# A change to a kernel

A Trainium2 kernel in Tile. Each change is traced through the code before it is run; then its result is given, and at the end why.

## The inputs

The reference program's inputs, by name, type and shape:

~~~text
x: float32 [8, 512, 512]
ctx_1024: float32 [8, 77, 512]
L0_xattn_Wq: float32 [512, 512]
L0_xattn_bq: float32 [512]
L0_xattn_Wk: float32 [512, 512]
L0_xattn_bk: float32 [512]
L0_xattn_Wv: float32 [512, 512]
L0_xattn_bv: float32 [512]
L0_xattn_Wo: float32 [512, 512]
L0_xattn_bo: float32 [512]
L0_ffn_ln1_weight: float32 [512]
L0_ffn_ln1_bias: float32 [512]
L0_ffn_ln2_weight: float32 [512]
L0_ffn_ln2_bias: float32 [512]
L0_ffn_qkv_weight: float32 [768, 512]
L0_ffn_proj_weight: float32 [512, 512]
L0_ffn_router_weight: float32 [512, 8]
L0_ffn_moe_w1: float32 [8, 512, 1024]
L0_ffn_moe_w2: float32 [8, 1024, 512]
~~~

## The kernel

This version passes the check below.

~~~python
from contextlib import ExitStack
import concourse.bass as bass
import concourse.tile as tile
from concourse import mybir
from concourse._compat import with_exitstack
from concourse.masks import make_identity
F32 = mybir.dt.float32
FR = mybir.dt.float32r
I32 = mybir.dt.int32
AF = mybir.ActivationFunctionType
ALU = mybir.AluOpType
AX = mybir.AxisListType
PSUM = bass.MemoryType.PSUM
DRAM = bass.MemoryType.DRAM
P = 128
D = 512
C = D // P
S = 8
L = 512
NB = L // P
NT = S * NB
SK = 77
HPC = 4
HK = HPC * SK
KCH = 103
KOFF = (0, 103, 205)
G = 4
QKV = 768
QH = QKV // 2
LATE = 32
SOON = 2
E = 8
F = 1024
FC = F // P
CAP = 1280
J = CAP // P
EPS = 1e-5
SCALE = 32.0 ** -0.5
NEG = -1.0e30
ZW = D + E
@with_exitstack
def xattn_moe_kernel(
    ctx: ExitStack,
    tc: tile.TileContext,
    x, ctxT, Wq, bq, Wk, bk, Wv, bv, Wo, bo,
    ln1w, ln1b, ln2w, ln2b, qkvT, projT, router, w1, w2, out,
):
    nc = tc.nc
    v, act, gp, pe = nc.vector, nc.scalar, nc.gpsimd, nc.tensor
    const = ctx.enter_context(tc.tile_pool(name="const", bufs=1))
    dram = ctx.enter_context(tc.tile_pool(name="dram", bufs=1, space=DRAM))
    zbuf = dram.tile([S * L, ZW], F32, name="zbuf")
    xbbuf = dram.tile([S * L, D], F32, name="xbbuf")
    obuf = dram.tile([S, P, C, 2, L], F32, name="obuf")
    vbuf = dram.tile([S, SK, 2, D], F32, name="vbuf")
    ident = const.tile([P, P], F32, name="ident")
    make_identity(nc, ident)
    ones_f = const.tile([P, P], F32, name="ones_f")
    gp.memset(ones_f, 1.0)
    ones = const.tile([P, P], FR, name="ones")
    v.tensor_copy(ones, ones_f)
    before_f = const.tile([P, P], F32, name="before_f")
    gp.affine_select(
        out=before_f, in_=ones_f, pattern=[[1, P]], compare_op=ALU.is_gt, fill=0.0,
        base=0, channel_multiplier=-1,
    )
    before = const.tile([P, P], FR, name="before")
    v.tensor_copy(before, before_f)
    mhalf = const.tile([P, 2, NB], F32, name="mhalf")
    gp.memset(mhalf, -0.5)
    vecs = []
    def vec(ap, name):
        t = const.tile([P, C], F32, name=name)
        vecs.append((t, ap))
        return t
    bq_s, bk_s = vec(bq, "bq_s"), vec(bk, "bk_s")
    l1w, l1b = vec(ln1w, "l1w"), vec(ln1b, "l1b")
    l2w, l2b = vec(ln2w, "l2w"), vec(ln2b, "l2b")
    gidx = const.tile([P, E * J], I32, name="gidx")
    sidx = const.tile([P, E * J], I32, name="sidx")
    cnt = const.tile([P, E], I32, name="cnt")
    def passes(out, hi_l, lo_l, hi_r, lo_r, first, last, pin=False):
        ins = pe.matmul(out, hi_l, hi_r, start=first, stop=False)
        if pin:
            tc.keep_in_program_order(ins)
        pe.matmul(out, hi_l, lo_r, start=False, stop=False)
        pe.matmul(out, lo_l, hi_r, start=False, stop=last)
    def split(hi, lo, src, hi_eng, lo_eng):
        (hi_eng.copy if hi_eng is act else hi_eng.tensor_copy)(hi, src)
        lo_eng.tensor_tensor(lo, src, hi, ALU.subtract)
    def minus_mean_r(pool, mv, r):
        t = pool.tile(list(r.shape), F32, name="nmr")
        gp.tensor_tensor(t, mv[:, :, 0:1].rearrange("p t o -> p (t o)"), r, ALU.mult)
        gp.tensor_scalar(t, t, -1.0, None, ALU.mult)
        return t
    def load_weight(raws, hi, lo, w, n, tag="raw"):
        for c in range(C):
            raw = raws.tile([P, QKV], F32, name="raw", tag=tag)
            nc.sync.dma_start(out=raw[:, 0:n], in_=w[c * P : (c + 1) * P, :])
            split(hi[:, c, :], lo[:, c, :], raw[:, 0:n], act, v)
    with ExitStack() as st1:
        px = st1.enter_context(tc.tile_pool(name="a_x", bufs=2))
        pxt = st1.enter_context(tc.tile_pool(name="a_xt", bufs=2))
        pwq = st1.enter_context(tc.tile_pool(name="a_wq", bufs=1))
        pkt = st1.enter_context(tc.tile_pool(name="a_kt", bufs=1))
        pd0 = st1.enter_context(tc.tile_pool(name="a_d0", bufs=1))
        wts = st1.enter_context(tc.tile_pool(name="a_w", bufs=1))
        ps_t = st1.enter_context(tc.tile_pool(name="a_ps_t", bufs=2, space=PSUM))
        wq_h = pwq.tile([P, C, D], FR, name="wq_h")
        wq_l = pwq.tile([P, C, D], FR, name="wq_l")
        identr = wts.tile([P, P], FR, name="identr")
        v.tensor_copy(identr, ident)
        cmask_f = wts.tile([P, HPC, SK], F32, name="cmask_f")
        gp.memset(cmask_f, 0.0)
        gp.affine_select(
            out=cmask_f, in_=cmask_f, pattern=[[0, HPC], [-1, SK]], compare_op=ALU.is_ge,
            fill=NEG, base=0, channel_multiplier=1,
        )
        cmask = wts.tile([P, HK], FR, name="cmask")
        v.tensor_copy(cmask, cmask_f.rearrange("p j k -> p (j k)"))
        bo_s = pkt.tile([P, D], F32, name="bo_s")
        kT = pkt.tile([P, C, S * SK], F32, name="kT")
        kdiag = [
            p.tile([P, 2, C, HPC, SK], FR, name=f"kdiag{i}") for i, p in enumerate((pd0, wts))
        ]
        vdiag = [
            p.tile([KCH, 2, 3, C, P], FR, name=f"vdiag{i}") for i, p in enumerate((pd0, wts))
        ]
        for t in kdiag:
            gp.memset(t.bitcast(F32), 0.0)
        for t in vdiag:
            gp.memset(t.bitcast(F32), 0.0)
        xs, xTs, qs, pTs, scs = {}, {}, {}, {}, {}
        def load_x(s):
            x4 = px.tile([P, NB, D], F32, name="x4")
            nc.sync.dma_start(
                out=x4, in_=x[s * L : (s + 1) * L, :].rearrange("(t p) d -> p t d", p=P)
            )
            xs[s] = [x4]
        def stats_x(s, t):
            if t == 0:
                xs[s].append(px.tile([P, NB, 2], F32, name="mv"))
            st = px.tile([P, 6], F32, name="st")
            v.bn_stats(st, xs[s][0][:, t, :])
            v.bn_aggr(xs[s][1][:, t, :], st)
        def norm_x(s):
            mv = xs[s].pop()
            r = px.tile([P, NB], F32, name="r")
            gp.tensor_scalar(r, mv[:, :, 1:2].rearrange("p t o -> p (t o)"), EPS, None, ALU.add)
            gp.tensor_tensor(r, r, mhalf[:, 0, :], ALU.pow)
            xs[s] += [r, minus_mean_r(px, mv, r)]
            xTs[s] = pxt.tile([P, 2, C, L], FR, name="xT")
        def transpose_x(s, t):
            x4, r, nmr = xs[s]
            xn = px.tile([P, D], F32, name="xn")
            gp.tensor_scalar(
                xn, x4[:, t, :], r[:, t : t + 1], nmr[:, t : t + 1], ALU.mult, ALU.add
            )
            tps = ps_t.tile([P, C, P], F32, name="tp")
            for c in range(C):
                pe.transpose(tps[:, c, :], xn[:, c * P : (c + 1) * P], ident)
            ts = slice(t * P, (t + 1) * P)
            split(xTs[s][:, 0, :, ts], xTs[s][:, 1, :, ts], tps, act, v)
            gp.tensor_tensor(x4[:, t, :], x4[:, t, :], bo_s, ALU.add)
            if t == NB - 1:
                nc.sync.dma_start(
                    out=xbbuf[s * L : (s + 1) * L, :].rearrange("(t p) d -> p t d", p=P), in_=x4
                )
        with ExitStack() as st0:
            kp = st0.enter_context(tc.tile_pool(name="k_w", bufs=1))
            kr = st0.enter_context(tc.tile_pool(name="k_r", bufs=4))
            kv2 = st0.enter_context(tc.tile_pool(name="k_v", bufs=2))
            ps_k = st0.enter_context(tc.tile_pool(name="k_ps", bufs=2, space=PSUM))
            ps_v = st0.enter_context(tc.tile_pool(name="k_psv", bufs=2, space=PSUM))
            wk_h = kp.tile([P, C, D], FR, name="wk_h")
            wk_l = kp.tile([P, C, D], FR, name="wk_l")
            ct_h = kp.tile([P, C, S * SK], FR, name="ct_h")
            ct_l = kp.tile([P, C, S * SK], FR, name="ct_l")
            wv_h = kp.tile([P, C, D], FR, name="wv_h")
            wv_l = kp.tile([P, C, D], FR, name="wv_l")
            def take(hi, lo, src, n, c):
                raw = kr.tile([P, S * SK], F32, name="raw")
                nc.sync.dma_start(out=raw[:, 0:n], in_=src[c * P : (c + 1) * P, :])
                split(hi[:, c, :], lo[:, c, :], raw[:, 0:n], act, v)
            for c in range(C):
                take(ct_h, ct_l, ctxT, S * SK, c)
                take(wk_h, wk_l, Wk, D, c)
            for c in range(C):
                take(wv_h, wv_l, Wv, D, c)
            for t, ap in vecs:
                nc.sync.dma_start(out=t, in_=ap)
            bv_s = kp.tile([P, D], F32, name="bv_s")
            nc.sync.dma_start(out=bv_s, in_=bv.partition_broadcast(P))
            nc.sync.dma_start(out=bo_s, in_=bo.partition_broadcast(P))
            load_x(0)
            for c in range(C):
                take(wq_h, wq_l, Wq, D, c)
            load_x(1)
            for m2 in range(C // 2):
                ms = (2 * m2, 2 * m2 + 1)
                kps = {m: ps_k.tile([P, 2, 512], F32, name="kps") for m in ms}
                for c in range(C):
                    for m in ms:
                        ws = slice(m * P, (m + 1) * P)
                        for h in range(2):
                            cols = slice(h * HK, (h + 1) * HK)
                            passes(
                                kps[m][:, h, 0:HK], wk_h[:, c, ws], wk_l[:, c, ws],
                                ct_h[:, c, cols], ct_l[:, c, cols], c == 0, c == C - 1,
                            )
                for m in ms:
                    act.activation(
                        kT[:, m, :].rearrange("p (h n) -> p h n", h=2), kps[m][:, :, 0:HK],
                        AF.Identity, bias=bk_s[:, m : m + 1],
                    )
            for s in range(S):
                vps = ps_v.tile([SK, D], F32, name="vps")
                ks = slice(s * SK, (s + 1) * SK)
                for c in range(C):
                    passes(
                        vps, ct_h[:, c, ks], ct_l[:, c, ks], wv_h[:, c, :], wv_l[:, c, :],
                        c == 0, c == C - 1,
                    )
                raw = kr.tile([P, S * SK], F32, name="raw")
                vf = raw[:SK, 0:D]
                v.tensor_tensor(vf, vps, bv_s[:SK, :], ALU.add)
                vr = kv2.tile([SK, 2, D], FR, name="vr")
                split(vr[:, 0, :], vr[:, 1, :], vf, act, gp)
                nc.sync.dma_start(out=vbuf[s], in_=vr.bitcast(F32))
        p5, p4, p2, p3 = (
            st1.enter_context(tc.tile_pool(name=f"a_{n}", bufs=n, reuse_waits="tile"))
            for n in (5, 4, 2, 3)
        )
        ps_s = st1.enter_context(tc.tile_pool(name="a_ps_s", bufs=2, space=PSUM, reuse_waits="tile"))
        ps_m = st1.enter_context(tc.tile_pool(name="a_ps_m", bufs=2, space=PSUM, reuse_waits="tile"))
        def keys(s, j):
            kd = kdiag[s % 2]
            rows = slice(32 * j, 32 * j + 32)
            split(
                kd[rows, 0, :, j, :], kd[rows, 1, :, j, :],
                kT[rows, :, s * SK : (s + 1) * SK], act, gp,
            )
        def values(s):
            vd = vdiag[s % 2]
            for i in range(3):
                for j in range(HPC):
                    own = max(KOFF[i], i * KCH)
                    a, b = max(own, j * SK), min(KOFF[i] + KCH, (j + 1) * SK)
                    if a < b:
                        for hl in range(2):
                            nc.sync.dma_start(
                                out=vd[a - KOFF[i] : b - KOFF[i], hl, i, :, 32 * j : 32 * j + 32]
                                .bitcast(F32),
                                in_=vbuf[s, a - j * SK : b - j * SK, hl, :].rearrange(
                                    "k (c d) -> k c d", c=C
                                )[:, :, 32 * j : 32 * j + 32],
                            )
        def queries(s, m):
            qps = ps_m.tile([P, L], F32, name="mm")
            ws = slice(m * P, (m + 1) * P)
            for c in range(C):
                passes(
                    qps, wq_h[:, c, ws], wq_l[:, c, ws], xTs[s][:, 0, c, :], xTs[s][:, 1, c, :],
                    c == 0, c == C - 1,
                )
            q = p5.tile([P, 2, L], FR, name="q")
            act.activation(q[:, 0, :], qps, AF.Identity, bias=bq_s[:, m : m + 1])
            v.scalar_tensor_tensor(
                q[:, 1, :], qps, bq_s[:, m : m + 1], q[:, 0, :], ALU.add, ALU.subtract
            )
            qs[s, m] = q
        def scores(s, c, tp):
            q, kd = qs[s, c], kdiag[s % 2]
            kc = [kd[:, hl, c, :, :].rearrange("p j k -> p (j k)") for hl in range(2)]
            sps = ps_s.tile([P, 2, 512], F32, name="sps")
            for k in range(2):
                t = 2 * tp + k
                ts = slice(t * P, (t + 1) * P)
                if t == 0:
                    pe.matmul(sps[:, k, 0:HK], identr, cmask, start=True, stop=False)
                passes(sps[:, k, 0:HK], q[:, 0, ts], q[:, 1, ts], kc[0], kc[1], t > 0, True)
            sv = sps[:, :, 0:HK].rearrange("p k (j n) -> p k j n", n=SK)
            mx = p3.tile([P, 2, HPC], F32, name="mx")
            v.tensor_reduce(mx, sv, AX.X, ALU.max)
            gp.tensor_scalar(mx, mx, -SCALE, None, ALU.mult)
            sc = p4.tile([P, 2, HPC, SK], F32, name="sc")
            sm = p4.tile([P, 2, HPC], F32, name="sm")
            for k in range(2):
                for j in range(HPC):
                    act.activation(
                        sc[:, k, j, :], sps[:, k, j * SK : (j + 1) * SK], AF.Exp,
                        bias=mx[:, k, j : j + 1], scale=SCALE,
                        accum_out=sm[:, k, j : j + 1] if tp else None,
                    )
            scs[s, c, tp] = sc, sm
        def normalise_p(s, c, tp):
            sc, sm = scs[s, c, tp]
            if tp == 0:
                v.tensor_reduce(sm, sc, AX.X, ALU.add)
            v.reciprocal(sm, sm)
            gp.tensor_tensor(
                sc, sc, sm.unsqueeze(3).to_broadcast([P, 2, HPC, SK]), ALU.mult
            )
        def transpose_p(s, c, tp):
            if tp == 0:
                pTs[s, c] = p2.tile([KCH, 2, 3, L], FR, name="pT")
            pT, sc = pTs[s, c], scs.pop((s, c, tp))[0]
            for k in range(2):
                t = 2 * tp + k
                scf = sc[:, k, :, :].rearrange("p j n -> p (j n)")
                tps = ps_t.tile([P, C, P], F32, name="tp")
                for i in range(3):
                    pe.transpose(tps[:KCH, i, :], scf[:, KOFF[i] : KOFF[i] + KCH], ident)
                ts = slice(t * P, (t + 1) * P)
                split(pT[:, 0, :, ts], pT[:, 1, :, ts], tps[:KCH, 0:3, :], act, v)
        def attend(s, c):
            pT, vd = pTs.pop((s, c)), vdiag[s % 2]
            ops = ps_m.tile([P, L], F32, name="mm")
            for i in range(3):
                passes(
                    ops, vd[:, 0, i, c, :], vd[:, 1, i, c, :], pT[:, 0, i, :], pT[:, 1, i, :],
                    i == 0, i == 2,
                )
            o = p3.tile([P, 2, L], FR, name="o")
            split(o[:, 0, :], o[:, 1, :], ops, act, v)
            nc.sync.dma_start(out=obuf[s, :, c, :, :], in_=o.bitcast(F32))
        def unit(h):
            return h // 8, h // 2 % 4, h % 2
        H = S * C * 2
        for h in range(-14, H + 3):
            if 0 <= h < H:
                scores(*unit(h))
            if 0 <= h - 1 < H:
                normalise_p(*unit(h - 1))
            if 0 <= h - 2 < H:
                transpose_p(*unit(h - 2))
            if 0 <= h - 3 < H and h % 2 == 0:
                attend(*unit(h - 3)[:2])
            for s in range(S):
                d = h - 8 * s
                if d == -14 and s > 1:
                    load_x(s)
                if -12 <= d < -8:
                    stats_x(s, d + 12)
                if d == -9:
                    norm_x(s)
                if -8 <= d < -4:
                    transpose_x(s, d + 8)
                if -6 <= d < -2:
                    keys(s, d + 6)
                if d == -3:
                    values(s)
                if d in (-4, -2, 0, 2):
                    queries(s, d // 2 + 2)
    with ExitStack() as st2:
        def pool(name, bufs, **kw):
            return st2.enter_context(
                tc.tile_pool(name=name, bufs=bufs, reuse_waits="tile", **kw)
            )
        p4 = pool("b_4", 4)
        pwo = pool("b_wo", 1)
        pwqkv = pool("b_wqkv", 1)
        pot = pool("b_ot", 2)
        pz = pool("b_z", 2)
        psm = pool("b_sm", 2)
        pres = pool("b_res", 10)
        pq = pool("b_q", 3)
        pkv = pool("b_kv", 2)
        p3 = pool("b_3", 3)
        wp = pool("b_w", 1)
        p1 = pool("b_1", 1)
        p2 = pool("b_2", 2)
        phid = pool("b_hid", 9)
        ps_t = pool("b_ps_t", 2, space=PSUM)
        ps_m = pool("b_ps_m", 4, space=PSUM)
        ps_r = pool("b_ps_r", 1, space=PSUM)
        ps_i = pool("b_ps_i", 1, space=PSUM)
        wo_h = pwo.tile([P, C, D], FR, name="wo_h")
        wo_l = pwo.tile([P, C, D], FR, name="wo_l")
        load_weight(p4, wo_h, wo_l, Wo, D, "pr")
        def in_columns(b):
            t = pz.tile([P, D], F32, name="z").rearrange("p (c n) -> p c n", c=C)
            v.tensor_copy(t, b.unsqueeze(2).to_broadcast([P, C, P]))
            return t
        bc = in_columns(l1b)
        wqkv_h = pwqkv.tile([P, C, QKV], FR, name="wqkv_h")
        wqkv_l = pwqkv.tile([P, C, QKV], FR, name="wqkv_l")
        bps = [ps_m.tile([P, D], F32, name="mm") for _ in range(2)]
        for c in range(C):
            raw = p4.tile([P, QKV], F32, name="raw", tag="pr")
            nc.sync.dma_start(out=raw, in_=qkvT[c * P : (c + 1) * P, :])
            act.activation(wqkv_h[:, c, :], raw, AF.Copy, scale=l1w[:, c : c + 1])
            v.scalar_tensor_tensor(
                wqkv_l[:, c, :], raw, l1w[:, c : c + 1], wqkv_h[:, c, :], ALU.mult, ALU.subtract
            )
            for h in range(2):
                pe.matmul(
                    bps[h][:, 0:QH], bc[:, c, :], raw[:, h * QH : (h + 1) * QH],
                    start=(c == 0), stop=(c == C - 1),
                )
        qb = pwqkv.tile([64, 2, QH], FR, name="qb")
        gp.memset(qb.bitcast(F32), 0.0)
        for h in range(2):
            hi = p4.tile([P, QH], FR, name="hi", tag="pr")
            v.tensor_copy(hi[0:64, :], bps[h][0:64, 0:QH])
            v.tensor_copy(qb[0:1, h, :], bps[h][0:1, 0:QH])
            v.tensor_tensor(qb[32:33, h, :], bps[h][32:33, 0:QH], hi[32:33, :], ALU.subtract)
        taken = wp.tile([P, E], FR, name="taken")
        gp.memset(taken.bitcast(F32), 0.0)
        idps = ps_i.tile([P, E * J], F32, name="idps")
        wpr_h = wp.tile([P, C, D], FR, name="wpr_h")
        wpr_l = wp.tile([P, C, D], FR, name="wpr_l")
        wrt = wp.tile([P, C, E], F32, name="wrt")
        rb = wp.tile([P, E], F32, name="rb")
        lsb = wp.tile([P, S, NB, E], F32, name="lsb")
        tok1 = wp.tile([P, S, NB], F32, name="tok1")
        first = wp.tile([P, NB, E], F32, name="first")
        ebase = wp.tile([P, NB, E], F32, name="ebase")
        col = wp.tile([P, P], F32, name="col")
        def prepare_later_steps():
            load_weight(p4, wpr_h, wpr_l, projT, D, "pr")
            nc.sync.dma_start(out=wrt, in_=router.rearrange("(c p) d -> p c d", p=P))
            bps = ps_r.tile([P, NB, E], F32, name="lps")
            bc = in_columns(l2b)
            for c in range(C):
                pe.matmul(
                    bps[:, 0, :], bc[:, c, :], wrt[:, c, :], start=(c == 0), stop=(c == C - 1)
                )
            v.tensor_copy(rb, bps[:, 0, :])
            for c in range(C):
                v.tensor_scalar(wrt[:, c, :], wrt[:, c, :], l2w[:, c : c + 1], None, ALU.mult)
            tok_i = wp.tile([P, S, NB], I32, name="tok_i")
            gp.iota(tok_i, pattern=[[L, S], [P, NB]], base=1, channel_multiplier=1)
            v.tensor_copy(tok1, tok_i)
            int8s = wp.tile([P, NB, E], I32, name="int8s")
            gp.iota(int8s, pattern=[[0, NB], [-1, E]], base=E, channel_multiplier=0)
            v.tensor_copy(first, int8s)
            v.tensor_scalar(ebase, first, -float(CAP), float(E * CAP), ALU.mult, ALU.add)
            col_i = wp.tile([P, P], I32, name="col_i")
            gp.iota(col_i, pattern=[[1, P]], base=0, channel_multiplier=0)
            v.tensor_copy(col, col_i)
        def transposed(src):
            tps = ps_t.tile([P, C, P], F32, name="tp")
            for c in range(C):
                ins = pe.transpose(tps[:, c, :], src[:, c * P : (c + 1) * P], ident)
                if c == 0:
                    tc.keep_in_program_order(ins)
            return tps
        HS = S // 2
        tiles = [(s, 0) for s in range(HS)]
        for t in range(NB - 1):
            for s in range(HS):
                tiles += [(HS + s, t), (s, t + 1)]
        tiles += [(HS + s, NB - 1) for s in range(HS)]
        def late(k):
            return LATE <= k
        kvs = {}
        ress, hids, zs, qs, scs, aos, z2s, mvs, rs = ({} for _ in range(9))
        def add_stats(key, k, ps, dst):
            if k % 2 == 0:
                mvs[key, k // 2] = psm.tile([P, 2, 2], F32, name=f"mv{key}")
            mv = mvs[key, k // 2][:, k % 2, :]
            if not late(k):
                v.scalar_tensor_tensor(
                    dst, ps, 1.0, dst, ALU.mult, ALU.add, accum_out=mv[:, 0:1]
                )
            else:
                pe.matmul(ps, ident, dst, start=False, stop=True)
                act.activation(dst, ps, AF.Copy, accum_out=mv[:, 0:1])
            v.tensor_scalar(mv[:, 0:1], mv[:, 0:1], -1.0 / D, None, ALU.mult)
            act.activation(ps, dst, AF.Square, bias=mv[:, 0:1], accum_out=mv[:, 1:2])
        def load(k):
            s, t = tiles[k]
            r0 = s * L + t * P
            res = pres.tile([P, D], F32, name="res")
            nc.sync.dma_start(out=res, in_=xbbuf[r0 : r0 + P, :])
            oT = pot.tile([P, C, 2, P], FR, name="oT")
            nc.sync.dma_start(out=oT.bitcast(F32), in_=obuf[s, :, :, :, t * P : (t + 1) * P])
            ress[k] = res, oT
        def cross_out(k):
            res, oT = ress[k]
            wps = ps_m.tile([P, D], F32, name="mm")
            for c in range(C):
                passes(
                    wps, oT[:, c, 0, :], oT[:, c, 1, :], wo_h[:, c, :], wo_l[:, c, :],
                    c == 0, c == C - 1 and not late(k), c == 0,
                )
            add_stats(1, k, wps, res)
        def norm1(u):
            mv = mvs.pop((1, u))
            var = mv[:, :, 1:2].rearrange("p t o -> p (t o)")
            r = psm.tile([P, 2, 2], F32, name="r")
            gp.tensor_scalar(r[:, 0, :], var, 1.0 / D, EPS, ALU.mult, ALU.add)
            gp.tensor_scalar(r[:, 1, :], var, (1.0 + EPS) / D, EPS * EPS, ALU.mult, ALU.add)
            gp.tensor_tensor(r, r, mhalf[:, :, 0:2], ALU.pow)
            nmr = psm.tile([P, 2, 2], F32, name="nmr1")
            mean = mv[:, :, 0:1].rearrange("p t o -> p o t")
            gp.tensor_tensor(nmr, r, mean.to_broadcast([P, 2, 2]), ALU.mult)
            rs[1, u] = r, nmr
        def norm_z(k):
            r, nmr = rs[1, k // 2]
            u = k % 2
            hid = phid.tile([P, D], F32, name="hid")
            z = pz.tile([P, D], F32, name="z")
            for i, dst in ((1, z), (0, hid)):
                act.activation(
                    dst, ress[k][0], AF.Identity, bias=nmr[:, i, u : u + 1],
                    scale=r[:, i, u : u + 1],
                )
            hids[k] = hid
            zs[k] = z
        def turn_z(k):
            hl = pz.tile([P, 2, C, P], FR, name="zThl")
            split(hl[:, 0], hl[:, 1], transposed(zs.pop(k)), act, v)
            zs[k] = hl
        def queries(k):
            s, t = tiles[k]
            hl = zs.pop(k)
            if s == 0:
                kvs[t] = pkv.tile([P, S, G, 64], F32, name="kv")
            q = pq.tile([P, G, 32, HPC], F32, name="q")
            for h in range(2):
                qps = ps_m.tile([P, D], F32, name="mm")
                cols = slice(h * QH, (h + 1) * QH)
                ins = pe.matmul(qps[:, 0:QH], ones[0:64, :], qb[:, h, :], start=True, stop=False)
                tc.keep_in_program_order(ins)
                for c in range(C):
                    passes(
                        qps[:, 0:QH], hl[:, 0, c, :], hl[:, 1, c, :],
                        wqkv_h[:, c, cols], wqkv_l[:, c, cols], False, c == C - 1,
                    )
                qv = qps[:, 0:QH].rearrange("p (g x) -> p g x", g=2)
                gs = slice(2 * h, 2 * h + 2)
                act.copy(
                    q[:, gs].rearrange("p g d j -> p g j d"),
                    qv[:, :, 0:128].rearrange("p g (j d) -> p g j d", d=32),
                )
                act.copy(kvs[t][:, s, gs, :], qv[:, :, 128:192])
            qs[k] = q
        def scores(k):
            s, t = tiles[k]
            n = s + 1
            q = qs.pop(k)
            sc = p3.tile([P, G, S, HPC], F32, name="sc")
            for g in range(G):
                pr = p4.tile([P, S, 32, HPC], F32, name="pr")
                gp.tensor_tensor(
                    pr[:, 0:n],
                    q[:, g].unsqueeze(1).to_broadcast([P, n, 32, HPC]),
                    kvs[t][:, 0:n, g, 0:32].unsqueeze(3).to_broadcast([P, n, 32, HPC]),
                    ALU.mult,
                )
                v.tensor_reduce(
                    sc[:, g, 0:n, :], pr[:, 0:n].rearrange("p n d j -> p n j d"), AX.X, ALU.add
                )
            scv = sc[:, :, 0:n, :]
            by_key = scv.rearrange("p g n j -> p g j n")
            mx = p2.tile([P, G, HPC], F32, name="mx")
            v.tensor_reduce(mx, by_key, AX.X, ALU.max)
            v.tensor_tensor(scv, scv, mx.unsqueeze(2).to_broadcast([P, G, n, HPC]), ALU.subtract)
            act.activation(scv, scv, AF.Exp, scale=SCALE)
            sm = p2.tile([P, G, HPC], F32, name="sm")
            v.tensor_reduce(sm, by_key, AX.X, ALU.add)
            v.reciprocal(sm, sm)
            v.tensor_tensor(scv, scv, sm.unsqueeze(2).to_broadcast([P, G, n, HPC]), ALU.mult)
            scs[k] = sc
        def attend(k):
            s, t = tiles[k]
            n = s + 1
            sc = scs.pop(k)
            ao = p2.tile([P, G, HPC, 32], F32, name="ao")
            for g in range(G):
                pr = p4.tile([P, S, HPC, 32], F32, name="pr")
                (v if g == 3 and n > 5 else gp).tensor_tensor(
                    pr[:, 0:n],
                    kvs[t][:, 0:n, g, 32:64].unsqueeze(2).to_broadcast([P, n, HPC, 32]),
                    sc[:, g, 0:n, :].unsqueeze(3).to_broadcast([P, n, HPC, 32]),
                    ALU.mult,
                )
                v.tensor_reduce(
                    ao[:, g], pr[:, 0:n].rearrange("p n j d -> p j d n"), AX.X, ALU.add
                )
            aos[k] = ao
        def turn_ao(k):
            ao = aos.pop(k)
            tps = ps_t.tile([P, C, P], F32, name="tp")
            for g in range(G):
                ins = pe.transpose(tps[:, g, :], ao[:, g].rearrange("p j d -> p (j d)"), ident)
                if g == 0:
                    tc.keep_in_program_order(ins)
            aT = p2.tile([P, 2, C, P], FR, name="aT")
            split(aT[:, 0], aT[:, 1], tps, act, v)
            aos[k] = aT
        def self_out(k):
            aT, hid, res = aos.pop(k), hids[k], ress.pop(k)[0]
            hps = ps_m.tile([P, D], F32, name="mm")
            for c in range(C):
                passes(
                    hps, aT[:, 0, c, :], aT[:, 1, c, :], wpr_h[:, c, :], wpr_l[:, c, :],
                    c == 0, c == C - 1 and not late(k), c == 0,
                )
            add_stats(2, k, hps, hid)
            gp.tensor_tensor(res, res, hid, ALU.add)
            s, t = tiles[k]
            r0 = s * L + t * P
            nc.sync.dma_start(out=out[r0 : r0 + P, :], in_=res)
        def norm2(u):
            mv = mvs.pop((2, u))
            r = psm.tile([P, 2], F32, name="r2")
            gp.tensor_scalar(
                r, mv[:, :, 1:2].rearrange("p t o -> p (t o)"), 1.0 / D, EPS, ALU.mult, ALU.add
            )
            gp.tensor_tensor(r, r, mhalf[:, 0, 0:2], ALU.pow)
            nmr = psm.tile([P, 2], F32, name="nmr2")
            gp.tensor_tensor(nmr, r, mv[:, :, 0:1].rearrange("p t o -> p (t o)"), ALU.mult)
            rs[2, u] = r, nmr
        def norm_z2(k):
            s, t = tiles[k]
            r, nmr = rs[2, k // 2]
            u = k % 2
            z = p2.tile([P, D], F32, name="z2")
            act.activation(
                z, hids.pop(k), AF.Identity, bias=nmr[:, u : u + 1], scale=r[:, u : u + 1]
            )
            r0 = s * L + t * P
            nc.sync.dma_start(out=zbuf[r0 : r0 + P, 0:D], in_=z)
            z2s[k] = z
        def turn_z2(k):
            zT = p2.tile([P, C, P], F32, name="zT")
            act.copy(zT, transposed(z2s.pop(k)))
            z2s[k] = zT
        def logits(k):
            s, t = tiles[k]
            zT = z2s.pop(k)
            lps = ps_r.tile([P, E], F32, name="lps")
            for c in range(C):
                ins = pe.matmul(
                    lps, zT[:, c, :], wrt[:, c, :], start=(c == 0), stop=(c == C - 1)
                )
                if c == 0:
                    tc.keep_in_program_order(ins)
            v.tensor_tensor(lsb[:, s, t, :], lps, rb, ALU.add)
        routed = {}
        def small(name, *shape):
            return p2.tile([P, NB, *shape], F32, name=name)
        def over_e(a):
            return a.unsqueeze(2).to_broadcast([P, NB, E])
        def route(s):
            lps = lsb[:, s]
            lg = small("lg", E)
            lmax = small("lmax")
            v.tensor_reduce(lmax, lps, AX.X, ALU.max)
            v.tensor_tensor(lg, lps, over_e(lmax), ALU.subtract)
            v.tensor_scalar(lg, lg, -104.0, None, ALU.max)
            cand, cmax = small("cand", E), small("cmax")
            oh = p2.tile([P, 2, NB, E], F32, name="oh")
            v.scalar_tensor_tensor(cand, lg, 0.0, first, ALU.is_equal, ALU.mult)
            v.tensor_reduce(cmax, cand, AX.X, ALU.max)
            v.tensor_tensor(oh[:, 0], cand, over_e(cmax), ALU.is_equal)
            v.scalar_tensor_tensor(lg, oh[:, 0], -1.0e6, lg, ALU.mult, ALU.add)
            m2 = small("m2")
            v.tensor_reduce(m2, lg, AX.X, ALU.max)
            v.tensor_tensor(cand, lg, over_e(m2), ALU.is_equal)
            v.tensor_tensor(cand, cand, first, ALU.mult)
            v.tensor_reduce(cmax, cand, AX.X, ALU.max)
            v.tensor_tensor(oh[:, 1], cand, over_e(cmax), ALU.is_equal)
            took = p2.tile([P, NB, E], FR, name="took")
            prev = p2.tile([P, NB, E], FR, name="prev")
            v.tensor_tensor(took, oh[:, 0], oh[:, 1], ALU.add)
            v.tensor_copy(prev[:, 0, :], taken)
            for t in range(1, NB):
                v.tensor_tensor(prev[:, t, :], prev[:, t - 1, :], took[:, t - 1, :], ALU.add)
            v.tensor_tensor(taken, prev[:, NB - 1, :], took[:, NB - 1, :], ALU.add)
            routed[s] = oh, m2, took, prev
        def places(s):
            oh, m2, took, prev = routed[s]
            mm = ps_m.tile([P, D], F32, name="mm")
            rflat = mm[:, 0 : NB * E]
            rps = rflat.rearrange("p (t e) -> p t e", e=E)
            pe.matmul(rflat, before, took.rearrange("p t e -> p (t e)"), start=True, stop=False)
            pe.matmul(rflat, ones, prev.rearrange("p t e -> p (t e)"), start=False, stop=True)
            full, place = small("full", E), small("place", E)
            v.tensor_scalar(full, rps, float(CAP), float(4 * E * CAP), ALU.is_ge, ALU.mult)
            v.tensor_tensor(place, rps, ebase, ALU.add)
            v.tensor_tensor(place, place, full, ALU.add)
            tmp = p2.tile([P, 2, NB, E], F32, name="tmp")
            v.tensor_tensor(tmp, oh, place.unsqueeze(1).to_broadcast([P, 2, NB, E]), ALU.mult)
            pl = p2.tile([P, 2, NB], F32, name="pl")
            v.tensor_reduce(pl, tmp, AX.X, ALU.add)
            pl_i = p2.tile([P, 2, NB], I32, name="pl_i")
            v.tensor_copy(pl_i, pl)
            at_i = p2.tile([P, 2, 2, NB], I32, name="at_i")
            v.tensor_scalar(at_i[:, 0], pl_i, P - 1, None, ALU.bitwise_and)
            v.tensor_scalar(at_i[:, 1], pl_i, 7, None, ALU.logical_shift_right)
            at = p2.tile([P, 2, 2, NB], F32, name="at")
            v.tensor_copy(at, at_i)
            e2, pk = small("e2"), p2.tile([P, 2, NB], F32, name="pk")
            act.activation(e2, m2, AF.Exp)
            den = small("den")
            v.tensor_scalar(den, e2, 1.0, None, ALU.add)
            v.reciprocal(pk[:, 0, :], den)
            v.tensor_tensor(pk[:, 1, :], e2, pk[:, 0, :], ALU.mult)
            weighted = p2.tile([P, 2, NB, E], F32, name="weighted")
            v.tensor_tensor(
                weighted, oh, pk.unsqueeze(3).to_broadcast([P, 2, NB, E]), ALU.mult
            )
            wexp = small("wexp", E)
            v.tensor_tensor(wexp, weighted[:, 0], weighted[:, 1], ALU.add)
            nc.sync.dma_start(
                out=zbuf[s * L : (s + 1) * L, D:ZW].rearrange("(t p) e -> p t e", p=P), in_=wexp
            )
            routed[s] = at
        def slots(s, k):
            at = routed[s]
            to_row = p2.tile([P, NB, P], FR, name="to_row")
            for t in range(NB):
                v.tensor_scalar(
                    to_row[:, t, :], col, at[:, 0, k, t : t + 1], tok1[:, s, t : t + 1],
                    ALU.is_equal, ALU.mult,
                )
            to_tile = p2.tile([P, NB, E * J], FR, name="to_tile")
            v.tensor_tensor(
                to_tile, at[:, 1, k, :].unsqueeze(2).to_broadcast([P, NB, E * J]),
                col[:, 0 : E * J].unsqueeze(1).to_broadcast([P, NB, E * J]), ALU.is_equal,
            )
            for t in range(NB):
                pe.matmul(
                    idps, to_row[:, t, :], to_tile[:, t, :],
                    start=(s == 0 and k == 0 and t == 0),
                    stop=(s == S - 1 and k == 1 and t == NB - 1),
                )
        for i in range(-6, NT + 11):
            def at_lag(f, lag):
                if 0 <= i + lag < NT:
                    f(i + lag)
            def at_pair(f, lag):
                if 0 <= i + lag < NT and (i + lag) % 2 == 1:
                    f((i + lag) // 2)
            def at_batch(f, lag):
                if 0 <= i + lag < NT and tiles[i + lag][1] == NB - 1:
                    f(tiles[i + lag][0])
            def at_z2(f, lag):
                for k in range(NT):
                    if k + lag - (SOON if k >= NT - 4 else 0) == i:
                        f(k)
            at_lag(load, 6)
            if i == -2:
                prepare_later_steps()
            at_lag(turn_ao, -2)
            at_lag(turn_z, 1)
            at_lag(cross_out, 5)
            at_z2(turn_z2, 6)
            at_lag(queries, 1)
            at_lag(scores, 0)
            at_lag(self_out, -2)
            at_batch(route, -7)
            at_z2(logits, 6)
            at_batch(places, -8)
            at_batch(lambda s: slots(s, 0), -9)
            at_batch(lambda s: slots(s, 1), -10)
            at_lag(attend, -1)
            at_pair(norm1, 5)
            at_pair(norm2, -2)
            at_lag(norm_z, 2)
            at_z2(norm_z2, 5)
        cps = ps_r.tile([P, E], F32, name="lps")
        pe.matmul(cps, ones, taken, start=True, stop=True)
        v.tensor_copy(cnt, cps)
        ids = p1.tile([P, E * J], F32, name="ids")
        none = p1.tile([P, E * J], F32, name="none")
        v.tensor_scalar(ids, idps, -1.0, None, ALU.add)
        v.tensor_scalar(none, ids, 0.0, float(2 * S * L), ALU.is_lt, ALU.mult)
        v.tensor_tensor(none, none, ids, ALU.add)
        v.tensor_copy(sidx, none)
        v.tensor_scalar(ids, ids, 0.0, None, ALU.max)
        v.tensor_copy(gidx, ids)
    with ExitStack() as st3:
        def pool(name, bufs, **kw):
            return st3.enter_context(
                tc.tile_pool(name=name, bufs=bufs, reuse_waits="tile", **kw)
            )
        p1 = pool("c_1", 1)
        raws = pool("c_r", 3)
        wsets = [[pool(f"c_w{i}{n}", 1) for n in range(4)] for i in range(2)]
        px = pool("c_x", 1)
        p2 = pool("c_2", 2)
        p4 = pool("c_4", 4)
        ps_t = pool("c_ps_t", 2, space=PSUM)
        ps_h = pool("c_ps_h", 2, space=PSUM)
        ps_y = pool("c_ps_y", 4, space=PSUM)
        NP = 2 * P
        counts = [
            nc.values_load(
                cnt[0:1, e : e + 1], min_val=0, max_val=S * L,
                skip_runtime_bounds_check_because="a count of tokens",
            )
            for e in range(E)
        ]
        zg = [p1.tile([P, 2, ZW], F32, name=f"zg{i}") for i in range(3)]
        xe = [px.tile([P, 2, C, NP], FR, name=f"xe{i}") for i in range(3)]
        def place_of(e, g):
            return 2 if g % 2 else (e + g // 2) % 2 if g == 0 else e % 2
        def gather(e, g):
            for i in range(2):
                c0 = e * J + 2 * g + i
                gp.indirect_dma_start(
                    out=zg[place_of(e, g)][:, i, :], out_offset=None, in_=zbuf[:, :],
                    in_offset=bass.IndirectOffsetOnAxis(ap=gidx[:, c0 : c0 + 1], axis=0),
                )
        def prepare(e, g):
            src, dst = zg[place_of(e, g)], xe[place_of(e, g)]
            f = p1.tile([P, C, NP], F32, name="xf")
            for c2 in range(2):
                tps = ps_t.tile([P, 2, NP], F32, name="tp")
                for k in range(2):
                    c = 2 * c2 + k
                    for i in range(2):
                        ins = pe.transpose(
                            tps[:, k, i * P : (i + 1) * P], src[:, i, c * P : (c + 1) * P], ident
                        )
                        if c + i == 0:
                            tc.keep_in_program_order(ins)
                    act.activation(
                        f[:, c, :], tps[:, k, :], AF.Identity,
                        bias=l2b[:, c : c + 1], scale=l2w[:, c : c + 1],
                    )
                cs = slice(2 * c2, 2 * c2 + 2)
                split(dst[:, 0, cs, :], dst[:, 1, cs, :], f[:, cs, :], v, gp)
        def load_weights(e):
            wpool = wsets[e % 2]
            w1h = wpool[0].tile([P, FC, C, P], FR, name="w1h")
            w1l = wpool[1].tile([P, FC, C, P], FR, name="w1l")
            w2h = wpool[2].tile([P, FC, D], FR, name="w2h")
            w2l = wpool[3].tile([P, FC, D], FR, name="w2l")
            w1v = w1[e].rearrange("(c p) f -> p c f", p=P)
            def kept(ins):
                if e > 0:
                    tc.keep_in_program_order(ins)
            def steps():
                for f in range(FC):
                    raw = raws.tile([P, C, P], F32, name="raw")
                    nc.sync.dma_start(out=raw, in_=w1v[:, :, f * P : (f + 1) * P])
                    kept(act.copy(w1h[:, f], raw))
                    v.tensor_tensor(w1l[:, f], raw, w1h[:, f], ALU.subtract)
                    yield
                for f in range(FC):
                    raw = raws.tile([P, D], F32, name="raw")
                    nc.sync.dma_start(out=raw, in_=w2[e, f * P : (f + 1) * P, :])
                    kept(act.copy(w2h[:, f], raw))
                    (v if e > 0 else gp).tensor_tensor(w2l[:, f], raw, w2h[:, f], ALU.subtract)
                    yield
            return (w1h, w1l, w2h, w2l), steps()
        def pair(e, g, ws, ahead, steps=()):
            steps = iter(steps)
            w1h, w1l, w2h, w2l = ws
            z, xs = zg[place_of(e, g)], xe[place_of(e, g)]
            rg = p2.tile([P, 2, D], F32, name="rg")
            for i in range(2):
                c0 = e * J + 2 * g + i
                gp.indirect_dma_start(
                    out=rg[:, i, :], out_offset=None, in_=out[:, :],
                    in_offset=bass.IndirectOffsetOnAxis(ap=gidx[:, c0 : c0 + 1], axis=0),
                )
            hs = []
            for f2 in range(FC // 2):
                hps = ps_h.tile([P, 2, NP], F32, name="hps")
                for k in range(2):
                    f = 2 * f2 + k
                    for c in range(C):
                        passes(
                            hps[:, k, :], w1h[:, f, c, :], w1l[:, f, c, :],
                            xs[:, 0, c, :], xs[:, 1, c, :], c == 0, c == C - 1,
                        )
                hf = p2.tile([P, 2, NP], F32, name="hf")
                tc.keep_in_program_order(act.activation(hf, hps, AF.Gelu_apprx_tanh))
                h = p4.tile([P, 2, 2, NP], FR, name="h")
                split(h[:, 0], h[:, 1], hf, v, v)
                hs.append(h)
                next(steps, None)
            for eg in ahead:
                prepare(*eg)
            for _ in range(FC // 2):
                next(steps, None)
            ys = [ps_y.tile([P, D], F32, name="yps") for _ in range(2)]
            for i in range(2):
                cs = slice(i * P, (i + 1) * P)
                for f in range(FC):
                    h, k = hs[f // 2], f % 2
                    passes(
                        ys[i], h[:, 0, k, cs], h[:, 1, k, cs], w2h[:, f, :], w2l[:, f, :],
                        f == 0, f == FC - 1,
                    )
            for i in range(2):
                c0 = e * J + 2 * g + i
                v.scalar_tensor_tensor(
                    rg[:, i, :], ys[i], z[:, i, D + e : D + e + 1], rg[:, i, :],
                    ALU.mult, ALU.add,
                )
                gp.indirect_dma_start(
                    out=out[:, :],
                    out_offset=bass.IndirectOffsetOnAxis(ap=sidx[:, c0 : c0 + 1], axis=0),
                    in_=rg[:, i, :], in_offset=None,
                    bounds_check=S * L - 1, oob_is_err=False,
                )
        def single(e, g, ws):
            w1h, w1l, w2h, w2l = ws
            z, xs = zg[place_of(e, g)], xe[place_of(e, g)]
            c0 = e * J + 2 * g
            rg = p2.tile([P, 2, D], F32, name="rg")
            gp.indirect_dma_start(
                out=rg[:, 0, :], out_offset=None, in_=out[:, :],
                in_offset=bass.IndirectOffsetOnAxis(ap=gidx[:, c0 : c0 + 1], axis=0),
            )
            hps = [ps_y.tile([P, D], F32, name="yps") for _ in range(2)]
            hfs = [p2.tile([P, C, P], F32, name="hf") for _ in range(2)]
            hs = [p4.tile([P, 2, C, P], FR, name="h") for _ in range(2)]
            ys = ps_y.tile([P, D], F32, name="yps")
            def fc1(k, cs):
                for c in cs:
                    fs = slice(C * k, C * k + C)
                    passes(
                        hps[k], xs[:, 0, c, 0:P], xs[:, 1, c, 0:P],
                        w1h[:, fs, c, :], w1l[:, fs, c, :], c == 0, c == C - 1, True,
                    )
            def turn(k):
                tps = ps_t.tile([P, C, P], F32, name="tp")
                for c in range(C):
                    ins = pe.transpose(tps[:, c, :], hfs[k][:, c, :], ident)
                    if c == 0:
                        tc.keep_in_program_order(ins)
                split(hs[k][:, 0], hs[k][:, 1], tps, act, v)
            def fc2(k, cs):
                for c in cs:
                    f = C * k + c
                    passes(
                        ys, hs[k][:, 0, c, :], hs[k][:, 1, c, :], w2h[:, f, :], w2l[:, f, :],
                        f == 0, f == FC - 1, True,
                    )
            fc1(0, range(C))
            act.activation(hfs[0].rearrange("p c n -> p (c n)"), hps[0], AF.Gelu_apprx_tanh)
            fc1(1, range(2))
            turn(0)
            fc1(1, range(2, C))
            act.activation(hfs[1].rearrange("p c n -> p (c n)"), hps[1], AF.Gelu_apprx_tanh)
            fc2(0, range(3))
            turn(1)
            fc2(0, range(3, C))
            fc2(1, range(C))
            v.scalar_tensor_tensor(
                rg[:, 0, :], ys, z[:, 0, D + e : D + e + 1], rg[:, 0, :], ALU.mult, ALU.add
            )
            gp.indirect_dma_start(
                out=out[:, :],
                out_offset=bass.IndirectOffsetOnAxis(ap=sidx[:, c0 : c0 + 1], axis=0),
                in_=rg[:, 0, :], in_offset=None,
                bounds_check=S * L - 1, oob_is_err=False,
            )
        ws, steps = load_weights(0)
        for _ in steps:
            pass
        gather(0, 0)
        prepare(0, 0)
        for e in range(E):
            gather(e, 1)
            nxt, steps = load_weights(e + 1) if e + 1 < E else (None, ())
            pair(e, 0, ws, [(e, 1)], steps)
            gather(e, 2)
            if e + 1 < E:
                gather(e + 1, 0)
            pair(e, 1, ws, [(e, 2)] + ([(e + 1, 0)] if e + 1 < E else []), steps)
            for g in range(2, J // 2):
                with tc.If(counts[e] > g * NP + P) as full:
                    more = g + 1 < J // 2
                    if more:
                        gather(e, g + 1)
                    pair(e, g, ws, [(e, g + 1)] if more else [])
                with full.Else():
                    with tc.If(counts[e] > g * NP):
                        single(e, g, ws)
            ws = nxt
def kernel(**inputs):
    import numpy as _np
    import concourse.bacc as _bacc
    from concourse.bass_utils import run_bass_kernel_spmd as _run
    a = {n: _np.asarray(t) for n, t in inputs.items()}
    def chunks(t):
        return t.reshape(C, P).T
    X, N = "L0_xattn_", "L0_ffn_"
    given = [
        ("x", a["x"].reshape(S * L, D)),
        ("ctxT", a["ctx_1024"].reshape(S * SK, D).T),
        ("Wq", a[X + "Wq"]), ("bq", chunks(a[X + "bq"])),
        ("Wk", a[X + "Wk"]), ("bk", chunks(a[X + "bk"])),
        ("Wv", a[X + "Wv"]), ("bv", a[X + "bv"]),
        ("Wo", a[X + "Wo"]), ("bo", a[X + "bo"]),
        ("ln1w", chunks(a[N + "ln1_weight"])), ("ln1b", chunks(a[N + "ln1_bias"])),
        ("ln2w", chunks(a[N + "ln2_weight"])), ("ln2b", chunks(a[N + "ln2_bias"])),
        ("qkvT", a[N + "qkv_weight"].T), ("projT", a[N + "proj_weight"].T),
        ("router", a[N + "router_weight"]),
        ("w1", a[N + "moe_w1"]), ("w2", a[N + "moe_w2"]),
    ]
    nc = _bacc.Bacc("TRN2", target_bir_lowering=False, num_devices=1)
    arrays, args = {}, []
    for name, t in given:
        t = _np.ascontiguousarray(t)
        arrays[f"in_{name}_dram"] = t
        args.append(
            nc.dram_tensor(f"in_{name}_dram", t.shape, F32, kind="ExternalInput").ap()
        )
    args.append(nc.dram_tensor("out_dram", (S * L, D), F32, kind="ExternalOutput").ap())
    with tile.TileContext(nc, schedule_with_timeline_sim=True) as tc:
        xattn_moe_kernel(tc, *args)
    r = _run(nc, [arrays], core_ids=[0])
    return r.results[0]["out_dram"].reshape(S, L, D)
~~~

## The check

Each version is built for the chip and then run in the instruction-level simulator with its race detector on. The run must end, and the outputs must be finite and agree with the reference within bounds. A version can fail by a data race, a semaphore race, a deadlock, NaN or inf, wrong values, a read of memory that it has not written, or a refusal by the build. The simulator fills memory that was never written with NaN and refuses most reads of bytes that still belong to an earlier tile. Tile gives a tile its slot at its first write; tiles of one tag take their slots in the order in which the code first writes them, while other ready work may be reordered; a deadlock over slots is found when the kernel is built. The race detector takes semaphore waits and drains, with what follows from them, as order. Queue order serves between TensorE's matmuls and transposes, except in the row-tile case below; on another engine it does not order a compute instruction's write after an earlier compute instruction's read, whatever the distance. It also counts as data races, when nothing orders them, two engines on one PSUM bank and 32-partition quadrant, reads included; two matmuls from different row tiles of one tiling mode into one bank and quadrant; and two Pool instructions in which different Q7 cores both read or both write the same 16 partitions, the cores being counted from each operand's start partition. A wait on an engine's compute instruction covers its earlier compute instructions. Most reads of SBUF or PSUM bytes last written under another tensor's name are refused, padding included.

## Change 1, to the kernel above

~~~diff
--- before.py
+++ after.py
@@ -27,8 +27,7 @@
 G = 4
 QKV = 768
 QH = QKV // 2
-LATE = 32
-SOON = 2
+LAGS = dict(ao=2, z=-1, cross=-5, z2=5, q=-1, sc=0, so=2, route=5, log=5, pl=6, s0=7, s1=7, at=1, n1=-5, n2=2, nz=-2, nz2=4, load=-6, soon=1)
 E = 8
 F = 1024
 FC = F // P
@@ -452,21 +451,13 @@
             for s in range(HS):
                 tiles += [(HS + s, t), (s, t + 1)]
         tiles += [(HS + s, NB - 1) for s in range(HS)]
-        def late(k):
-            return LATE <= k
         kvs = {}
         ress, hids, zs, qs, scs, aos, z2s, mvs, rs = ({} for _ in range(9))
         def add_stats(key, k, ps, dst):
             if k % 2 == 0:
                 mvs[key, k // 2] = psm.tile([P, 2, 2], F32, name=f"mv{key}")
             mv = mvs[key, k // 2][:, k % 2, :]
-            if not late(k):
-                v.scalar_tensor_tensor(
-                    dst, ps, 1.0, dst, ALU.mult, ALU.add, accum_out=mv[:, 0:1]
-                )
-            else:
-                pe.matmul(ps, ident, dst, start=False, stop=True)
-                act.activation(dst, ps, AF.Copy, accum_out=mv[:, 0:1])
+            v.scalar_tensor_tensor(dst, ps, 1.0, dst, ALU.mult, ALU.add, accum_out=mv[:, 0:1])
             v.tensor_scalar(mv[:, 0:1], mv[:, 0:1], -1.0 / D, None, ALU.mult)
             act.activation(ps, dst, AF.Square, bias=mv[:, 0:1], accum_out=mv[:, 1:2])
         def load(k):
@@ -483,7 +474,7 @@
             for c in range(C):
                 passes(
                     wps, oT[:, c, 0, :], oT[:, c, 1, :], wo_h[:, c, :], wo_l[:, c, :],
-                    c == 0, c == C - 1 and not late(k), c == 0,
+                    c == 0, c == C - 1, c == 0,
                 )
             add_stats(1, k, wps, res)
         def norm1(u):
@@ -597,7 +588,7 @@
             for c in range(C):
                 passes(
                     hps, aT[:, 0, c, :], aT[:, 1, c, :], wpr_h[:, c, :], wpr_l[:, c, :],
-                    c == 0, c == C - 1 and not late(k), c == 0,
+                    c == 0, c == C - 1, c == 0,
                 )
             add_stats(2, k, hps, hid)
             gp.tensor_tensor(res, res, hid, ALU.add)
@@ -739,30 +730,31 @@
             def at_batch(f, lag):
                 if 0 <= i + lag < NT and tiles[i + lag][1] == NB - 1:
                     f(tiles[i + lag][0])
+            g = LAGS
             def at_z2(f, lag):
                 for k in range(NT):
-                    if k + lag - (SOON if k >= NT - 4 else 0) == i:
+                    if k + lag - (g["soon"] if k >= NT - 4 else 0) == i:
                         f(k)
-            at_lag(load, 6)
+            at_lag(load, -g["load"])
             if i == -2:
                 prepare_later_steps()
-            at_lag(turn_ao, -2)
-            at_lag(turn_z, 1)
-            at_lag(cross_out, 5)
-            at_z2(turn_z2, 6)
-            at_lag(queries, 1)
-            at_lag(scores, 0)
-            at_lag(self_out, -2)
-            at_batch(route, -7)
-            at_z2(logits, 6)
-            at_batch(places, -8)
-            at_batch(lambda s: slots(s, 0), -9)
-            at_batch(lambda s: slots(s, 1), -10)
-            at_lag(attend, -1)
-            at_pair(norm1, 5)
-            at_pair(norm2, -2)
-            at_lag(norm_z, 2)
-            at_z2(norm_z2, 5)
+            at_lag(turn_ao, -g["ao"])
+            at_lag(turn_z, -g["z"])
+            at_lag(cross_out, -g["cross"])
+            at_z2(turn_z2, g["z2"])
+            at_lag(queries, -g["q"])
+            at_lag(scores, -g["sc"])
+            at_lag(self_out, -g["so"])
+            at_batch(route, -g["route"])
+            at_z2(logits, g["log"])
+            at_batch(places, -g["pl"])
+            at_batch(lambda s: slots(s, 0), -g["s0"])
+            at_batch(lambda s: slots(s, 1), -g["s1"])
+            at_lag(attend, -g["at"])
+            at_pair(norm1, -g["n1"])
+            at_pair(norm2, -g["n2"])
+            at_lag(norm_z, -g["nz"])
+            at_z2(norm_z2, g["nz2"])
         cps = ps_r.tile([P, E], F32, name="lps")
         pe.matmul(cps, ones, taken, start=True, stop=True)
         v.tensor_copy(cnt, cps)
~~~

### Trace

1. The diff, hunk by hunk.
 - Constants: `LATE`, `SOON` go; `LAGS` comes, a dict of trip offsets.
 - `add_stats`: the PE plus ACT branch for late tiles goes. Every tile uses `v.scalar_tensor_tensor` on a `ps_m` bank (tag "mm"), `dst` and `mv`.
 - `cross_out`, `self_out`: the `stop` flag of the last matmul becomes `c == C - 1`.
 - Stage 2 loop: all lags come from `g = LAGS`. Touched are `z2s` (tag z2), zT, `lps` in `ps_r`, `lsb`, the `routed` tiles and `idps`.

2. Names. `late` has no remaining caller: `add_stats`, `cross_out` and `self_out` drop it. `SOON` is replaced in `at_z2`. `g` is assigned in the kernel's scope. `scores`, `attend` and `turn_ao` each bind their own `g` as a loop variable, and later functions take `g` as a parameter. The later `for g in range(2, J // 2)` rebinds it only after the stage 2 loop. No name error.

3. `add_stats` for k = 32 and up: NT = 8*4 = 32, so k runs 0..31 and `LATE <= k` with LATE = 32 was never true. The removed branch was never traced, and `not late(k)` was always true. The emitted instructions here are unchanged. Closed by the value NT = 32.

4. Lags that did not move. Old `at_lag(f, lag)` ran k = i + lag. New: load +6, turn_ao -2, turn_z +1, cross_out +5, queries +1, scores 0, self_out -2, attend -1, norm1 +5, norm2 -2, norm_z +2. All equal the old numbers. Changed are z2 6 to 5, log 6 to 5, nz2 5 to 4, soon 2 to 1, route 7 to 5, places 8 to 6, slots 9 and 10 to 7 and 7.

5. Is `rs[2, u]` there when `norm_z2(k)` now runs? norm2(u) is traced at i - 2 = 2u + 1, so i = 2u + 3. For k = 0, norm_z2 is at i = 4 and norm2(0) at i = 3. For k = 28, norm_z2 is at 28 + 4 - 1 = 31, norm2(14) also at 31, and `at_pair(norm2, ...)` stands above `at_z2(norm_z2, ...)`. For k = 29 it is i = 32. The dict entry and the tile writes precede every use.

6. Does `turn_z2(k)` follow `norm_z2(k)`? Trips k + 5 against k + 4, and for k >= 28 trips k + 4 against k + 3. Yes. `self_out(k)` at k + 2 fills `hids[k]` stats earlier still.

7. Slots around the soon step, tag z2 with 2 bufs: trip 31 runs turn_z2(26) first, then norm_z2(27) and norm_z2(28), two live tiles. Trip 32 turns both (zT, 2 bufs), then runs logits(27) and logits(28), then norm_z2(29). The `lps` tag has one slot, and each logits reads its slot into `lsb` before the next one writes it. No cycle of slots appears.

8. When do batches end? `tiles`: indices 0..3 are (0..3, 0); 4..11 alternate (4,0),(0,1),...,(7,0),(3,1); 12..19 likewise with t = 1 and 2; 20..27 are (4,2),(0,3),(5,2),(1,3),(6,2),(2,3),(7,2),(3,3); 28..31 are (4..7, 3). So t = 3 for k = 21, 23, 25, 27 (s = 0..3) and k = 28..31 (s = 4..7).

9. Does `route(s)` come after the logits it reads? `route` takes `lps = lsb[:, s]` and starts with `v.tensor_reduce(lmax, lps, AX.X, ALU.max)`, which reads all four t of the batch. The only writer of `lsb` is `v.tensor_tensor(lsb[:, s, t, :], lps, rb, ALU.add)` in `logits`.
 - Old: route at k + 7, logits at k + 6, one trip apart.
 - New, k = 21: route(0) at `i + lag = 21` with lag -5, so i = 26. logits(21) at 21 + 5 = 26, with no soon term since 21 < 28. Same trip.
 - Inside a trip, `at_batch(route, -g["route"])` stands before `at_z2(logits, g["log"])`. So route(0) is traced first, and `lsb[:, 0, 3, :]` has no write ahead of it.

10. Could scheduling put logits(21) first? Tile takes dependencies from traced accesses. With the read traced first, the later write is a write after read on the same bytes, so it is ordered after the read. `lsb` has no memset. Its slot was taken at the first logits, k = 0 at trip 5, which wrote only `lsb[:, 0, 0, :]`. By trip 26, batch 0 has t = 0, 1, 2 from k = 0, 5, 13 and nothing at t = 3. The eight floats at that index are either memory never written or bytes left by a stage 1 tile that held the space. The read is certain on every schedule.

11. The other batches. k = 23: both at 28, same order, same hole; k = 25 at 30 and k = 27 at 32 likewise. k = 28: route at 33, logits at 28 + 5 - 1 = 32, one trip ahead and sound; k = 29..31 likewise. The fault covers batches 0..3.

12. Later users. places at k + 6 follows route at k + 5. slots(s, 0) and slots(s, 1) both at k + 7 follow places, in order of s, so the `idps` start at s = 0, k = 0 stays first. The last trip is 31 + 7 = 38, within range(-6, 43). `at` with 2 bufs: places(s+1) writes the second slot, and in trip k + 7 places for the following batch precedes slots(s) in the code. For s = 4, slots is at 35. places(5) is at 35 and takes another slot while `at` of s = 4 is live; places(6) at 36 comes after slots(4). Two slots suffice.

13. Forecast. PSUM, slots and the dropped late branch show nothing. What decides is the first `tensor_reduce` of `route(0)`, reading `lsb[:, 0, 3, :]` before its only write. NaN or wrong counts could only follow that read. The expected first failure is a read of memory not written, or still holding another tile's bytes.

Verdict before the run: it reads memory that it has not written, or goes out of bounds (chance of passing: 3 in 100).

### Result

The version read memory that it had not written, or went out of bounds.

~~~text
RuntimeError: Attempt to read data for sbuf tensor lsb_4531 (id: 484) accessed memory that's potentially conflicting with
  - q_3691 (line 265, id: 402)
~~~

## Trying a fix

Steps 9 to 11 found this. `lsb_4531` is the tile `lsb`; `q_3691` (line 265) is the `q` of stage 1's `queries`, whose bytes remain. `logits` must be traced before `route` in their shared trip; swapping the calls supplies that for batches 0 to 3 and keeps every lag.

~~~diff
--- before.py
+++ after.py
@@ -746,6 +746,6 @@
             at_lag(scores, -g["sc"])
             at_lag(self_out, -g["so"])
+            at_z2(logits, g["log"])
             at_batch(route, -g["route"])
-            at_z2(logits, g["log"])
             at_batch(places, -g["pl"])
             at_batch(lambda s: slots(s, 0), -g["s0"])
~~~

At trip 26 `logits(21)` now writes `lsb[:, 0, 3, :]` before `route(0)` reads it; trips 28, 30 and 32 follow the same order, and batches 4 to 7 stay one trip apart. `route` issues no TensorE work, so the traced TensorE order is unchanged, and `turn_z2` still precedes `logits`. The remaining risk is a race from the earlier lags, hidden so far; two slots suffice for `took`, `oh` and `at`, so a slot deadlock from the swap weighs little. Chance of passing: 88 in 100.

The patched version passed the check.

The patched version passed, which confirms that the early read was the only fault the check sees in change 1, and that the shortened lags hide no slot deadlock or race that the check can find; it was not run on a chip. The patch cures the fault. It keeps every lag, gives up nothing of the change, and covers batches 0 to 3 with one swap, so no other place needs mending.

## Why change 1 failed

Tile takes dependencies from the order in which accesses are traced, so a write traced after a read of the same bytes only waits behind that read and can never supply it. Before the change the same code order was safe: for batches 0 to 3 `logits` ran at k + 6 and `route` at k + 7, one trip apart, and for batches 4 to 7 `SOON` put `logits` at k + 4, three trips ahead.

A chip would be harmed too: stale bytes would serve as router logits for the last 128 tokens of batches 0 to 3, and enter `taken` as well. No chip run is shown.

The trace in hindsight. The trace's forecast was right. Step 9 decided it by comparing trips 26 and 26 and the order inside the trip. Step 10 left two cases, memory never written or "bytes left by a stage 1 tile"; the message settles it as another tile's bytes.

Step 12 has a false sentence: "in trip k + 7 places for the following batch precedes slots(s)". For s = 0, 1, 2 the following batch ends at k + 2, so its places runs at k + 8, after slots: places(1) is at trip 29, slots(0) at 28. The sentence holds only for s = 3 to 6. Its conclusion that two `at` slots suffice stands, and the patched version keeps those lags.

The doubts closed in steps 2, 3 and 5 to 7 are compatible with the patched version's pass.

To carry over. When lags in a software-pipelined loop are shortened until a producer and its consumer fall in the same trip, check which call stands first in the trip body, and do so for every tile index, each with the offset that applies to it, since one such as `soon` moves only some of them.
